# A change to a kernel

A Trainium2 kernel in Tile for eight cores. Each change is traced through the code before it is run; then its result is given, and at the end why.

## The inputs

From the reference program:

~~~python
kernel_name = 'mk_seq_preln_d2_jaxref_r8_2ea513'
~~~

The reference program's inputs, by name, type and shape, before any split over the cores:

~~~text
L0_attn_x: bfloat16 [2, 1024, 128]
L0_attn_Wg: bfloat16 [128, 128]
L0_attn_bg: bfloat16 [128]
L0_attn_Wv: bfloat16 [128, 128]
L0_attn_bv: bfloat16 [128]
L0_attn_Wd: bfloat16 [128, 128]
L0_attn_bd: bfloat16 [128]
L0_ffn_norm_scale: bfloat16 [128]
L0_ffn_w_router: bfloat16 [8, 128]
L0_ffn_w_up: bfloat16 [8, 512, 128]
L0_ffn_w_down: bfloat16 [8, 128, 256]
L1_attn_Wqkv: bfloat16 [1536, 128]
L1_attn_Wo: bfloat16 [128, 512]
L1_ffn_Wr: bfloat16 [128, 8]
L1_ffn_br: bfloat16 [8]
L1_ffn_W1: bfloat16 [8, 128, 512]
L1_ffn_b1: bfloat16 [8, 512]
L1_ffn_W2: bfloat16 [8, 512, 128]
L1_ffn_b2: bfloat16 [8, 128]
~~~

## The kernel

This version passes the check below.

~~~python
import numpy as np
import ml_dtypes
from contextlib import ExitStack
from concourse import mybir
import concourse.bass as bass
F32 = mybir.dt.float32
BF = mybir.dt.bfloat16
U32 = mybir.dt.uint32
I32 = mybir.dt.int32
ACT = mybir.ActivationFunctionType
ALU = mybir.AluOpType
AX = mybir.AxisListType
ENG = mybir.EngineType
G8 = [list(range(8))]
ALL = ("core_a", "core_b", "hbm")
def input_shard_spec():
    return {
        "L0_attn_x": ("core_a", ("core_b", "hbm"), None),
        "L0_ffn_w_up": (ALL, None, None),
        "L0_ffn_w_down": (ALL, None, None),
        "L1_attn_Wqkv": (ALL, None),
    }
def _const_bf():
    ident = np.eye(128)
    tri = np.triu(np.ones((128, 128)))
    T, D = 1024, 64
    pos = np.arange(T, dtype=np.float32)[:, None]
    div = np.exp(np.arange(0, D, 2, dtype=np.float32) * np.float32(-np.log(10000.0) / D))
    ang = pos * div
    pe = np.stack([np.sin(ang), np.cos(ang)], axis=-1).reshape(T, D)
    peT = np.concatenate([pe.T, pe.T], axis=0)
    neg = -1e30 * (1.0 - tri)
    a = np.concatenate([ident, 0.5 * ident, tri, neg], axis=1).astype(ml_dtypes.bfloat16)
    sel = np.repeat(0.5 * np.eye(8), 128, axis=1).astype(ml_dtypes.bfloat16)
    return a, sel, peT.astype(ml_dtypes.bfloat16)
GSCALE = (74.0 * 8.0 / 160.0 / 1.012) ** -8
def _core_table():
    t = np.zeros((8, 24), np.float32)
    for r in range(8):
        for s in range(8):
            m = 1.0 if (s // 4 == r // 4 and s > r) else 0.0
            t[r, s] = m
            t[r, 8 + s] = 1.0 - m
            t[r, 16 + s] = 1.0 if s // 4 == r // 4 else 0.0
    return t
def kernel(tc, ins, outs):
    with ExitStack() as es:
        es.enter_context(tc.manual_schedule(engines={ENG.PE, ENG.Activation, ENG.DVE}))
        _body(tc, ins, outs, es)
def _body(tc, ins, outs, es):
    nc = tc.nc
    P = es.enter_context(tc.sbuf_pool(name="sb", bufs=1))
    W2 = es.enter_context(tc.sbuf_pool(name="rot", bufs=3))
    cbf, sel_c, pet = _const_bf()
    cbf_d = nc.inline_tensor(cbf, name="cbf")
    sel_d = nc.inline_tensor(sel_c, name="selc")
    pet_d = nc.inline_tensor(pet, name="pet")
    ct_d = nc.inline_tensor(_core_table(), name="ctab")
    x = P.tile([128, 2, 128], BF, name="x")
    nc.sync.dma_start(out=x[:], in_=ins["L0_attn_x"].rearrange("b (p t) d -> p (b t) d", t=2))
    cb = P.tile([128, 512], BF, name="cb")
    nc.sync.dma_start(out=cb[:, 0:256], in_=cbf_d[:, 0:256])
    wup = P.tile([128, 2, 2, 128], BF, name="wup")
    nc.sync.dma_start(out=wup[:], in_=ins["L0_ffn_w_up"].rearrange("o (g p j) d -> p (o g) j d", g=2, p=128))
    wg3 = P.tile([128, 3, 128], BF, name="wg3")
    brow = P.tile([1, 4, 128], BF, name="brow")
    pid = nc.gpsimd.partition_id()
    ct = P.tile([128, 24], F32, name="ct")
    nc.gpsimd.dma_start(out=ct[:], in_=ct_d[bass.ds(pid, 1), :].to_broadcast([128, 24]))
    nc.gpsimd.dma_start(out=brow[:, 2, :], in_=ins["L0_attn_bv"][:].unsqueeze(0))
    for i, k in enumerate(["L0_attn_Wd", "L0_attn_Wg", "L0_attn_Wv"]):
        nc.sync.dma_start(out=wg3[:, i, :], in_=ins[k][:, :])
        if i < 2:
            nc.sync.dma_start(out=brow[:, i, :], in_=ins[("L0_attn_bd", "L0_attn_bg")[i]][:].unsqueeze(0))
    wdn = P.tile([128, 256], BF, name="wdn")
    nc.sync.dma_start(out=wdn[:], in_=ins["L0_ffn_w_down"].rearrange("o d f -> (o d) f"))
    nc.sync.dma_start(out=brow[:, 3, :], in_=ins["L0_ffn_norm_scale"][:].unsqueeze(0))
    wr0 = P.tile([8, 128], BF, name="wr0")
    nc.sync.dma_start(out=wr0[:], in_=ins["L0_ffn_w_router"][:, :])
    wqkv = P.tile([96, 2, 128], BF, name="wqkv")
    nc.sync.dma_start(out=wqkv[:], in_=ins["L1_attn_Wqkv"].rearrange("(p j) d -> p j d", j=2))
    wo = P.tile([128, 512], BF, name="wo")
    wr1 = P.tile([128, 8], BF, name="wr1")
    nc.sync.dma_start(out=wr1[:], in_=ins["L1_ffn_Wr"][:, :])
    br1 = P.tile([1, 8], BF, name="br1")
    nc.sync.dma_start(out=br1[:], in_=ins["L1_ffn_br"][:].unsqueeze(0))
    b1r = P.tile([8, 512], BF, name="b1r")
    nc.sync.dma_start(out=b1r[:], in_=ins["L1_ffn_b1"][:, :])
    b2r = P.tile([1, 8, 128], BF, name="b2r")
    nc.sync.dma_start(out=b2r[:], in_=ins["L1_ffn_b2"][:, :].unsqueeze(0))
    sel = P.tile([8, 8, 128], BF, name="sel")
    nc.sync.dma_start(out=sel[:].rearrange("k e d -> k (e d)"), in_=sel_d[:, :])
    pe = P.tile([128, 1024], BF, name="pe")
    w1 = P.tile([128, 8, 512], BF, name="w1")
    w2 = P.tile([128, 8, 4, 128], BF, name="w2")
    ident = cb[:, 0:128]
    hident = cb[:, 128:256]
    tri = cb[:, 256:384]
    neg = cb[:, 384:512]
    eps5 = P.tile([128, 1], F32, name="eps5")
    nc.vector.memset(eps5[:], 1e-5)
    eps11 = P.tile([128, 1], F32, name="eps11")
    nc.vector.memset(eps11[:], 1e-11)
    ones = P.tile([128, 1], BF, name="ones")
    nc.vector.memset(ones[:], 1.0)
    onesf = P.tile([64, 128], F32, name="onesf")
    nc.vector.memset(onesf[:], 1.0)
    tinyf = P.tile([64, 128], F32, name="tinyf")
    nc.vector.memset(tinyf[:], 1.0 / 60000.0)
    orow = P.tile([1, 128], BF, name="orow")
    nc.vector.memset(orow[:], 1.0)
    hrow = P.tile([1, 1], BF, name="hrow")
    nc.vector.memset(hrow[:], 0.5)
    qrt = P.tile([1, 1], BF, name="qrt")
    nc.vector.memset(qrt[:], 0.25)
    zeros = P.tile([128, 256], BF, name="zeros")
    nc.vector.memset(zeros[:], 0.0)
    wz = P.tile([128, 512], BF, name="wz")
    nc.vector.memset(wz[:], 0.0)
    iot = P.tile([128, 8], F32, name="iot")
    for e in range(8):
        nc.vector.memset(iot[:, e : e + 1], float(e))
    Q = P.tile([128, 1024], BF, name="Q")
    KZ = [P.tile([128, 1024], BF, name="KZ%d" % b) for b in range(2)]
    V = P.tile([128, 16, 65], BF, name="V")
    attF = P.tile([64, 2, 1024], BF, name="attF")
    junk = P.tile([128, 4], F32, name="junk")
    def preload(fn, after):
        nc.scalar.activation(junk[:, 0:1], after, fn, scale=0.0)
    def stats(src, tag):
        st = P.tile([128, 2, 6], F32, name="st" + tag)
        mv = P.tile([128, 2, 2], F32, name="mv" + tag)
        for t in range(2):
            nc.vector.bn_stats(st[:, t, :], src[:, t, :])
        for t in range(2):
            nc.vector.bn_aggr(mv[:, t, :], st[:, t, :])
        return mv
    def root(mv, tag, eps, scale=1.0):
        sd = P.tile([128, 2], F32, name="sd" + tag)
        nc.scalar.activation(sd[:], mv[:, :, 1], ACT.Sqrt, bias=eps[:], scale=scale)
        return sd
    def inv(sd, tag):
        rs = P.tile([128, 2], F32, name="rs" + tag)
        nc.vector.reciprocal(rs[:], sd[:])
        return rs
    def normalize(dst, src, mv, rs, eng=None):
        for t in range(2):
            (eng or nc.vector).tensor_scalar(dst[:, t, :], src[:, t, :], mv[:, t, 0:1], rs[:, t : t + 1], ALU.subtract, ALU.mult)
    def flip2(ps, src):
        for t in range(2):
            nc.tensor.transpose(ps[:, t, :], src[:, t, :], ident)
    with tc.psum_pool(name="psA", bufs=1) as pa:
        pwm = pa.tile([128, 256], F32, name="pwm")
        def warm(n, cols=256, to=None):
            for _ in range(n):
                nc.tensor.matmul((pwm if to is None else to)[:, 0:cols], lhsT=wz[:, 0:128], rhs=wz[:, 0:cols], start=True, stop=True)
        preload(ACT.Sqrt, eps5[:])
        mvA = stats(x, "A")
        sdA = root(mvA, "A", eps5)
        preload(ACT.Silu, sdA[:, 0:1])
        rsA = inv(sdA, "A")
        xa = P.tile([128, 2, 128], BF, name="xa")
        normalize(xa, x, mvA, rsA)
        pw = pa.tile([128, 4, 128], BF, name="pw", tag="pw")
        for g in range(2):
            for j in range(2):
                nc.tensor.transpose(pw[:, g * 2 + j, :], wup[:, g, j, :], ident)
        wmu = P.tile([128, 512], BF, name="wmu")
        nc.vector.tensor_copy(wmu[:], pw[:].rearrange("p a b -> p (a b)"))
        wall = P.tile([128, 8, 512], BF, name="wall")
        wdall = P.tile([128, 8, 256], BF, name="wdall")
        srcv = P.tile([128, 8, 2], F32, name="srcv")
        cca = tc.collective(replica_groups=G8, shared_outs=[wall[:], srcv[:], wdall[:]], sems=3)
        cc = cca.__enter__()
        nw = cc.remote_dma_broadcast_einops(wall[:], wmu[:], remote_sem=cc.sems[0], repeat="R p f -> S p R f")
        ptA = pa.tile([128, 2, 128], BF, name="ptA", tag="pt")
        flip2(ptA, xa)
        xaT = P.tile([128, 256], BF, name="xaT")
        nc.vector.tensor_copy(xaT[:].rearrange("d (p t) -> d t p", t=2), ptA[:])
        pb = pa.tile([128, 4], F32, name="pb", tag="pb")
        pbv = pa.tile([128, 1], F32, name="pbv")
        bcol = P.tile([128, 2], F32, name="bcol")
        bcv = P.tile([128, 1], F32, name="bcv")
        for i in range(2):
            nc.tensor.matmul(pb[:, i : i + 1], lhsT=brow[:, i, :], rhs=hrow[:, 0:1], start=True, stop=True)
        nc.vector.tensor_copy(bcol[:], pb[:, 0:2])
        gts = []
        pg3 = []
        for i in range(3):
            pg = pa.tile([128, 256], F32, name="pg%d" % i)
            nc.tensor.matmul(pg[:], lhsT=wg3[:, i, :], rhs=xaT[:], start=True, stop=True)
            pg3.append(pg)
            if i == 1:
                nc.tensor.matmul(pbv[:], lhsT=brow[:, 2, :], rhs=orow[:, 0:1], start=True, stop=True)
                nc.vector.tensor_copy(bcv[:], pbv[:])
        for i, sc in enumerate((0.5, 0.5, 1.0)):
            tg = P.tile([128, 256], F32 if i == 0 else BF, name="tg%d" % i)
            nc.scalar.activation(tg[:], pg3[i][:], ACT.Tanh, bias=bcol[:, i : i + 1] if i < 2 else bcv[:], scale=sc)
            gts.append(tg)
        td, tg, tv = gts
        a = P.tile([128, 256], F32, name="a")
        nc.vector.tensor_scalar(a[:], td[:], 0.499, 0.5, ALU.mult, ALU.add)
        Pp = P.tile([128, 256], BF, name="Pp")
        nc.vector.tensor_tensor_scan(Pp[:], a[:], zeros[:], 1.0, ALU.mult, ALU.add)
        xs = P.tile([128, 256], BF, name="xs")
        nc.vector.scalar_tensor_tensor(xs[:], tg[:], 1.0, tv[:], ALU.add, ALU.mult)
        ssrc = P.tile([128, 8, 2], F32, name="ssrc")
        ptot = P.tile([128, 8], F32, name="ptot")
        nc.gpsimd.tensor_scalar(ptot[:], ct[:, 0:8], Pp[:, 255:256], None, ALU.mult)
        nc.gpsimd.tensor_tensor(ssrc[:, :, 0], ptot[:], ct[:, 8:16], ALU.add)
        hl = P.tile([128, 256], BF, name="hl")
        nc.vector.tensor_tensor_scan(hl[:], a[:], xs[:], 0.0, ALU.mult, ALU.add)
        nc.vector.tensor_scalar(ssrc[:, :, 1], ct[:, 0:8], hl[:, 255:256], None, ALU.mult)
        ns = cc.remote_dma_broadcast_einops(srcv[:], ssrc[:], remote_sem=cc.sems[1], rearrange="R p S c -> S p R c")
        pwd = pa.tile([128, 2, 128], BF, name="pwd", tag="pt")
        for j in range(2):
            nc.tensor.transpose(pwd[:, j, :], wdn[:].rearrange("d (p j) -> d j p", j=2)[:, j, :], ident)
        wmd = P.tile([128, 256], BF, name="wmd")
        nc.scalar.copy(wmd[:], pwd[:].rearrange("p a b -> p (a b)"))
        preload(ACT.Sqrt, wmd[:, 0:1])
        nd = cc.remote_dma_broadcast_einops(wdall[:], wmd[:], remote_sem=cc.sems[2], repeat="R p f -> S p R f")
        cc.wait_inc(cc.sems[1], ns, acquire=[srcv[:]])
        cc.wait_inc(cc.sems[0], nw, acquire=[wall[:]])
        cc.wait_inc(cc.sems[2], nd, acquire=[wdall[:]])
        cca.__exit__(None, None, None)
        px = pa.tile([128, 2, 128], F32, name="px", tag="pg0")
        hlv = hl[:].rearrange("e (p t) -> e t p", t=2)
        ppv = Pp[:].rearrange("e (p t) -> e t p", t=2)
        for t in range(2):
            nc.tensor.matmul(px[:, t, :], lhsT=hlv[:, t, :], rhs=hident, start=(t == 0), stop=False)
        warm(3)
        pq = pa.tile([128, 2, 96], BF, name="pq", tag="pt")
        for j in range(2):
            nc.tensor.transpose(pq[:, j, :], wqkv[:, j, :], ident[0:96, 0:96])
        wqkT = P.tile([128, 192], BF, name="wqkT")
        nc.scalar.copy(wqkT[:].rearrange("d (p j) -> d j p", j=2), pq[:])
        pm = pa.tile([128, 48], BF, name="pm", tag="pb")
        nc.tensor.transpose(pm[:, 0:8], wr0[:], ident[0:8, 0:8])
        for j in range(4):
            nc.tensor.transpose(pm[:, 8 + 8 * j : 16 + 8 * j], b1r[:].rearrange("e (p j) -> e j p", j=4)[:, j, :], ident[0:8, 0:8])
        pns = pa.tile([128, 1], F32, name="pns", tag="pg1")
        nc.tensor.matmul(pns[:], lhsT=brow[:, 3, :], rhs=orow[:, 0:1], start=True, stop=True)
        b1T = P.tile([128, 4, 8], F32, name="b1T")
        nc.scalar.copy(b1T[:].rearrange("p j e -> p (j e)"), pm[:, 8:40])
        gC = P.tile([64, 2, 64], BF, name="gC")
        hin = P.tile([128, 8], F32, name="hin")
        hini = nc.vector.tensor_tensor_scan(hin[:], srcv[:, :, 0], srcv[:, :, 1], 0.0, ALU.mult, ALU.add)
        for wdst, wsrc in (
            (cb[:, 256:512], cbf_d[:, 256:512]),
            (wo[:], ins["L1_attn_Wo"][:, :]),
            (pe[:], pet_d[:, :]),
            (w1[:], ins["L1_ffn_W1"].rearrange("e d f -> d e f")),
            (w2[:], ins["L1_ffn_W2"].rearrange("e (p j) d -> p e j d", j=4)),
        ):
            dma = nc.sync.dma_start(out=wdst, in_=wsrc)
            tc.add_manual_dep(dma.ins, hini.ins.name, mybir.DependencyInfo(mybir.DependencyClass.Sync, mybir.DependencyReason.DATA), reason="bulk load after the scan exchange")
        dg = P.tile([128, 128], BF, name="dg")
        nc.vector.tensor_scalar(dg[:], hident, hin[:, 7:8], None, ALU.mult)
        for t in range(2):
            nc.tensor.matmul(px[:, t, :], lhsT=ppv[:, t, :], rhs=dg[:], start=False, stop=(t == 1))
        i64 = ident[0:64, 0:64]
        pC = pa.tile([64, 2, 64], F32, name="pC", tag="pg2")
        for i in range(2):
            w_ = wqkT[:, i * 64 : i * 64 + 64]
            nc.tensor.matmul(pC[:, i, :], lhsT=w_, rhs=w_, start=True, stop=False)
            nc.tensor.matmul(pC[:, i, :], lhsT=i64, rhs=i64, start=False, stop=True)
        x1 = P.tile([128, 2, 128], F32, name="x1")
        nc.vector.tensor_tensor(x1[:], px[:], x[:], ALU.add)
        warm(6)
        mvB = stats(x1, "B")
        nscol = P.tile([128, 1], F32, name="nscol")
        nc.vector.tensor_copy(nscol[:], pns[:])
        wrT = P.tile([128, 8], BF, name="wrT")
        nc.vector.tensor_copy(wrT[:], pm[:, 0:8])
        nc.vector.tensor_scalar(gC[:], pC[:], 16.0, -16.0, ALU.min, ALU.max)
        sdX = root(mvB, "X", eps11, scale=1.0 + 1e-6)
        sdB = root(mvB, "B", eps5)
        def square(gram, tag, l):
            p_ = pa.tile([64, 2, 64], F32, name="pX" + tag, tag="pg2")
            for i in range(2):
                nc.tensor.matmul(p_[:, i, :], lhsT=gram[:, i if l else 1 - i, :], rhs=gram[:, 1 - i if l else i, :], start=True, stop=True)
            return p_
        gX = [P.tile([64, 2, 64], BF, name="gX%d" % i) for i in range(2)]
        gX4 = P.tile([64, 2, 64], F32, name="gX4")
        pX = square(gC, "0", True)
        nc.scalar.copy(gX[0][:], pX[:])
        warm(2)
        pX = square(gX[0], "1", False)
        nc.scalar.copy(gX[1][:], pX[:])
        preload(ACT.Silu, sdB[:, 0:1])
        rsX = inv(sdX, "X")
        xn = P.tile([128, 2, 128], BF, name="xn")
        normalize(xn, x1, mvB, rsX)
        ptB = pa.tile([128, 2, 128], BF, name="ptB", tag="pt")
        flip2(ptB, xn)
        warm(1)
        pX = square(gX[1], "2", False)
        nc.scalar.activation(gX4[:], pX[:], ACT.Copy, scale=GSCALE)
        warm(1)
        xnT = P.tile([128, 2, 128], BF, name="xnT")
        nc.vector.tensor_scalar(xnT[:], ptB[:], nscol[:], None, ALU.mult)
        rsB = inv(sdB, "B")
        psr = pa.tile([128, 2, 8], F32, name="psr", tag="pg1")
        for t in range(2):
            nc.tensor.matmul(psr[:, t, :], lhsT=xnT[:, t, :], rhs=wrT[:], start=True, stop=True)
        mx = P.tile([128, 2, 8], F32, name="mx")
        ix = P.tile([128, 2, 8], U32, name="ix")
        rsc = P.tile([128, 2, 8], F32, name="rsc")
        nc.vector.tensor_copy(rsc[:], psr[:])
        for t in range(2):
            nc.vector.max(mx[:, t, :], rsc[:, t, :])
        nc.vector.max_index(ix[:, 0, :], mx[:, 0, :], rsc[:, 0, :])
        dl = P.tile([128, 2], F32, name="dl")
        nc.vector.tensor_tensor(dl[:], mx[:, :, 0], mx[:, :, 1], ALU.subtract)
        nc.vector.max_index(ix[:, 1, :], mx[:, 1, :], rsc[:, 1, :])
        tdl = P.tile([128, 2], F32, name="tdl")
        oh = P.tile([128, 2, 2, 8], BF, name="oh")
        osum = P.tile([128, 2, 8], BF, name="osum")
        odif = P.tile([128, 2, 8], BF, name="odif")
        we = P.tile([128, 2, 8], BF, name="we")
        for k in range(2):
            nc.vector.tensor_tensor(oh[:, k], iot[:].unsqueeze(1).to_broadcast([128, 2, 8]), ix[:, :, k : k + 1].to_broadcast([128, 2, 8]), ALU.is_equal)
        nc.vector.tensor_tensor(osum[:], oh[:, 0], oh[:, 1], ALU.add)
        nc.vector.tensor_tensor(odif[:], oh[:, 0], oh[:, 1], ALU.subtract)
    base = P.tile([128, 2, 128], F32, name="base")
    xe = P.tile([128, 8, 256], BF, name="xe")
    wbs = P.tile([128, 8, 256], BF, name="wbs")
    wr1f = P.tile([128, 8], F32, name="wr1f")
    with tc.psum_pool(name="psB", bufs=1, reuse_waits="tile") as pb_:
        pacc = pb_.tile([128, 2, 128], F32, name="pacc")
        xnTf = xnT[:].rearrange("d t p -> d (t p)")
        normalize(base, x1, mvB, rsB, eng=nc.gpsimd)
        nc.gpsimd.tensor_tensor(base[:], base[:], x1[:], ALU.add)
        gm = P.tile([64, 192], F32, name="gm")
        gsq = P.tile([64, 128], F32, name="gsq")
        gCf = gC[:].rearrange("p a b -> p (a b)")
        nc.gpsimd.tensor_tensor(gm[:, 0:64], gX4[:, 0, :], gX4[:, 1, :], ALU.mult)
        nc.gpsimd.tensor_tensor(gsq[:], gCf, gCf, ALU.mult)
        nc.gpsimd.tensor_tensor(gm[:, 64:192], gsq[:], gsq[:], ALU.mult)
        def gate(e):
            pg = pb_.tile([128, 2, 256], F32, name="pgt", tag="pgt", bufs=2)
            for j in range(2):
                nc.tensor.matmul(pg[:, j, :], lhsT=wall[:, e, (2 + j) * 128 : (3 + j) * 128], rhs=xnTf, start=True, stop=True)
            sg = W2.tile([128, 2, 256], BF, name="sg", bufs=6)
            nc.scalar.activation(sg[:], pg[:], ACT.Silu)
            return sg
        def wbc(q):
            pw2 = pb_.tile([128, 2, 256], F32, name="pwb", tag="pwb", bufs=2)
            for i in range(2):
                nc.tensor.matmul(pw2[:, i, :], lhsT=sel[:, 2 * q + i, :], rhs=weT[:], start=True, stop=True)
            return pw2
        def up(e, src=None):
            pu = pb_.tile([128, 2, 256], F32, name="pu", tag="pu", bufs=3)
            for j in range(2):
                nc.tensor.matmul(pu[:, j, :], lhsT=wall[:, e, j * 128 : (j + 1) * 128], rhs=xe[:, e, :] if src is None else src, start=True, stop=True)
            return pu
        def glu(pu, sg):
            h = W2.tile([128, 2, 256], BF, name="h", bufs=4)
            nc.vector.tensor_tensor(h[:], pu[:], sg[:], ALU.mult)
            return h
        def down(e, h):
            for t in range(2):
                for j in range(2):
                    nc.tensor.matmul(pacc[:, t, :], lhsT=h[:, j, t * 128 : (t + 1) * 128], rhs=wdall[:, e, j * 128 : (j + 1) * 128], start=False, stop=(e == 7 and t == 1 and j == 1))
        def down_scaled(e, h):
            py = pb_.tile([128, 2, 128], F32, name="py", tag="pwb", bufs=2)
            for t in range(2):
                for j in range(2):
                    nc.tensor.matmul(py[:, t, :], lhsT=h[:, j, t * 128 : (t + 1) * 128], rhs=wdall[:, e, j * 128 : (j + 1) * 128], start=(j == 0), stop=(j == 1))
            y = W2.tile([128, 2, 128], BF, name="y", bufs=2)
            for t in range(2):
                nc.scalar.activation(y[:, t, :], py[:, t, :], ACT.Copy, scale=wef[:, t, e : e + 1])
            return y
        def acc(e, y):
            nc.tensor.matmul(pacc[:].rearrange("p t d -> p (t d)"), lhsT=hident, rhs=y[:].rearrange("p t d -> p (t d)"), start=(e == 0), stop=False)
        paccf = pacc[:].rearrange("p t d -> p (t d)")
        wef = P.tile([128, 2, 2], F32, name="wef")
        sgs, us, hs, ys = {}, {}, {}, {}
        def spread(q, w):
            nc.scalar.copy(wbs[:, 2 * q : 2 * q + 2, :], w[:])
            for k in range(2 * q, 2 * q + 2):
                nc.gpsimd.tensor_tensor(xe[:, k, :], wbs[:, k, :], xnTf, ALU.mult)
        sgs[0] = gate(0)
        us[0] = up(0, xnTf)
        nc.scalar.activation(tdl[:], dl[:], ACT.Tanh, scale=0.5)
        sgs[1] = gate(1)
        us[1] = up(1, xnTf)
        for t in range(2):
            nc.vector.scalar_tensor_tensor(we[:, t, :], odif[:, t, :], tdl[:, t : t + 1], osum[:, t, :], ALU.mult, ALU.add)
        pwt = pb_.tile([8, 2, 128], BF, name="pwt", tag="pu", bufs=3)
        nc.vector.tensor_copy(wef[:], we[:, :, 0:2])
        hs[0] = glu(us[0], sgs[0])
        sgs[2] = gate(2)
        flip2(pwt, we)
        warm(3, to=paccf)
        ys[0] = down_scaled(0, hs[0])
        weT = P.tile([8, 256], BF, name="weT")
        nc.vector.tensor_copy(weT[:], pwt[:].rearrange("e t p -> e (t p)"))
        wb1 = wbc(1)
        hs[1] = glu(us[1], sgs[1])
        wb2 = wbc(2)
        warm(2, to=paccf)
        for e in range(2, 4):
            nc.vector.tensor_tensor(xe[:, e, :], wb1[:, e - 2, :], xnTf, ALU.mult)
        spread(2, wb2)
        sgs[3] = gate(3)
        us[2] = up(2)
        ys[1] = down_scaled(1, hs[1])
        us[3] = up(3)
        acc(0, ys[0])
        spread(3, wbc(3))
        acc(1, ys[1])
        for e in range(2, 9):
            if e < 8:
                hs[e] = glu(us[e], sgs[e])
            if e + 2 < 8:
                sgs[e + 2] = gate(e + 2)
            if e == 3:
                nc.vector.tensor_scalar(wr1f[:], wr1[:], 1.0 / 1024.0, None, ALU.mult)
            if e + 2 < 8:
                us[e + 2] = up(e + 2)
            if e == 8:
                pul = pb_.tile([128, 256], F32, name="pul", tag="pu", bufs=3)
                warm(4, to=pul)
            if e >= 3:
                down(e - 1, hs[e - 1])
        pgs = pb_.tile([128, 192], F32, name="pgs", tag="pwb", bufs=2)
        nc.tensor.matmul(pgs[:, 0:64], lhsT=onesf[:], rhs=gm[:, 0:64], start=True, stop=True)
        nc.tensor.matmul(pgs[:, 64:192], lhsT=tinyf[:], rhs=gm[:, 64:192], start=True, stop=True)
        x2 = P.tile([128, 2, 128], F32, name="x2")
        nc.vector.tensor_tensor(x2[:], pacc[:], base[:], ALU.add)
    preload(ACT.Sqrt, sgs[7][:, 0, 0:1])
    gtot = P.tile([128, 1], F32, name="gtot")
    gjunk = P.tile([128, 192], F32, name="gjunk")
    nc.scalar.activation(gjunk[:], pgs[:], ACT.Copy, accum_out=gtot[:])
    xall = P.tile([128, 8, 256], BF, name="xall")
    xcT = P.tile([128, 256], BF, name="xcT")
    mvC = stats(x2, "C")
    sdC = root(mvC, "C", eps5)
    preload(ACT.Exp, sdC[:, 0:1])
    safe = P.tile([128, 1], F32, name="safe")
    nc.vector.tensor_scalar(safe[:], gtot[:], 1.0, None, ALU.is_lt)
    wide = P.tile([1, 1], I32, name="wide")
    nc.vector.tensor_scalar(wide[:], gtot[0:1, :], 1.0, None, ALU.is_ge)
    rsC = inv(sdC, "C")
    xc = P.tile([128, 2, 128], BF, name="xc")
    normalize(xc, x2, mvC, rsC)
    attT = P.tile([64, 2, 1024], BF, name="attT")
    arx = P.tile([64, 8, 256], BF, name="arx")
    with tc.psum_pool(name="psC", bufs=1, reuse_waits="tile") as pc:
        pwc = pc.tile([128, 512], F32, name="pwc", tag="po", bufs=2)
        ptC = pc.tile([128, 2, 128], BF, name="ptC", tag="pt2")
        warm(6, to=pwc)
        po = pc.tile([64, 8, 128], BF, name="pwo", tag="po", bufs=2)
        for h in range(8):
            nc.tensor.transpose(po[:, h, :], wo[:, h * 64 : h * 64 + 64], ident)
        woT = P.tile([64, 8, 128], BF, name="woT")
        nc.scalar.copy(woT[:], po[:])
        flip2(ptC, xc)
        nc.vector.tensor_copy(xcT[:].rearrange("d (p t) -> d t p", t=2), ptC[:])
        with tc.collective(replica_groups=G8, shared_outs=[xall[:]], sems=1) as cc:
            n = cc.remote_dma_broadcast_einops(xall[:], xcT[:], remote_sem=cc.sems[0], repeat="R p f -> S p R f")
            cc.wait_inc(cc.sems[0], n, acquire=[xall[:]])
        xf = xall[:].rearrange("d r c -> d (r c)")
        nc.vector.memset(KZ[0][64:128, :], 0.0)
        nc.vector.memset(KZ[1][0:64, :], 0.0)
        nc.vector.memset(V[:, :, 64:65], 1.0)
        nc.vector.memset(attF[:], 0.0)
        def vproj(b):
            pv = pc.tile([128, 8, 64], F32, name="pv", tag="po", bufs=2)
            for i in range(8):
                nc.tensor.matmul(pv[:, i, :], lhsT=xf[:, b * 1024 + i * 128 : b * 1024 + (i + 1) * 128], rhs=wqkT[:, 128:192], start=True, stop=True)
            nc.vector.tensor_copy(V[:, b * 8 : b * 8 + 8, 0:64], pv[:])
        rwide = nc.values_load(wide[0:1, 0:1], engines=[ENG.PE, ENG.DVE, ENG.Activation], min_val=0, max_val=1)
        kq = {}
        for c in range(2):
            for i in range(2):
                kq[c, i] = pc.tile([128, 512], F32, name="kq", tag="ps", bufs=5)
                nc.tensor.matmul(kq[c, i][:], lhsT=ident, rhs=pe[:, c * 512 : c * 512 + 512], start=True, stop=False)
        pwk = pc.tile([128, 512], F32, name="pwk", tag="po", bufs=2)
        warm(34, cols=64, to=pwk)
        for c in range(2):
            for i, w0 in enumerate((64, 0)):
                for b in range(2):
                    nc.tensor.matmul(kq[c, i][b * 64 : b * 64 + 64, :], lhsT=wqkT[:, w0 : w0 + 64], rhs=xf[:, b * 1024 + c * 512 : b * 1024 + c * 512 + 512], start=False, stop=True)
        def kcopy(eng, b, lo, hi):
            eng(KZ[b][b * 64 : b * 64 + 64, lo:hi], kq[lo // 512, 0][b * 64 : b * 64 + 64, lo % 512 : lo % 512 + hi - lo])
        for lo in (0, 256):
            for b in range(2):
                kcopy(nc.scalar.copy, b, lo, lo + 256)
        nc.vector.tensor_scalar(Q[:, 384:512], kq[0, 1][:, 384:512], safe[:], None, ALU.mult)
        nc.vector.tensor_scalar(Q[:, 0:384], kq[0, 1][:, 0:384], safe[:], None, ALU.mult)
        nc.vector.tensor_scalar(Q[:, 512:1024], kq[1, 1][:], safe[:], None, ALU.mult)
        for b in range(2):
            kcopy(nc.vector.tensor_copy, b, 512, 1024)
        def exact():
            QM = [P.tile([128, 1024], BF, name="QM%d" % b) for b in range(2)]
            negT = P.tile([128, 128], F32, name="negT")
            nc.vector.tensor_tensor(negT[:], tri, ident, ALU.subtract)
            nc.vector.tensor_scalar(negT[:], negT[:], -1e30, None, ALU.mult)
            def bank(shape, name):
                return pc.tile(shape, F32, name=name, tag="po", bufs=2)
            for c in range(2):
                t_ = bank([128, 512], "fq")
                nc.tensor.matmul(t_[:], lhsT=ident, rhs=pe[:, c * 512 : c * 512 + 512], start=True, stop=False)
                for b in range(2):
                    nc.tensor.matmul(t_[b * 64 : b * 64 + 64, :], lhsT=wqkT[:, 0:64], rhs=xf[:, b * 1024 + c * 512 : b * 1024 + c * 512 + 512], start=False, stop=True)
                for b in range(2):
                    nc.vector.tensor_copy(QM[b][:, c * 512 : c * 512 + 512], t_[:])
            fm = P.tile([128, 2, 8, 2], F32, name="fm")
            for b in range(2):
                for qt in range(8):
                    W = (qt + 1) * 128
                    for i, c0 in enumerate(range(0, W, 512)):
                        n = min(W, c0 + 512) - c0
                        fs = bank([128, 512], "fs")
                        nc.tensor.matmul(fs[:, 0:n], lhsT=QM[0][:, qt * 128 : qt * 128 + 128], rhs=KZ[b][:, c0 : c0 + n], start=True, stop=True)
                        if c0 + n == W:
                            nc.vector.tensor_tensor(fs[:, n - 128 : n], fs[:, n - 128 : n], negT[:], ALU.add)
                        nc.vector.reduce_max(fm[:, b, qt, i : i + 1], fs[:, 0:n], axis=AX.X)
            nc.vector.tensor_tensor(fm[:, :, 4:8, 0], fm[:, :, 4:8, 0], fm[:, :, 4:8, 1], ALU.max)
            fmb = P.tile([128, 2, 8], BF, name="fmb")
            nc.vector.tensor_scalar(fmb[:], fm[:, :, :, 0], -1.0, None, ALU.mult)
            for b, r in ((0, 64), (1, 0)):
                for c in range(2):
                    fr = bank([128, 512], "fr")
                    for j in range(4):
                        nc.tensor.matmul(fr[r : r + 1, j * 128 : j * 128 + 128], lhsT=fmb[:, b, 4 * c + j : 4 * c + j + 1], rhs=ident, start=True, stop=True)
                    nc.vector.tensor_copy(QM[b][r : r + 1, c * 512 : c * 512 + 512], fr[r : r + 1, :])
                nc.vector.memset(KZ[b][r : r + 1, :], 1.0)
            for b in range(2):
                for c in range(2):
                    fo = pc.tile([128, 512], F32, name="fo", tag="pt2")
                    kts = 4 * c + 4
                    for kt in range(kts):
                        q0 = max(kt * 128, c * 512)
                        n = c * 512 + 512 - q0
                        fs = bank([128, 512], "fs")
                        nc.tensor.matmul(fs[:, 0:n], lhsT=KZ[b][:, kt * 128 : kt * 128 + 128], rhs=QM[b][:, q0 : q0 + n], start=True, stop=True)
                        if kt * 128 >= c * 512:
                            nc.vector.tensor_tensor(fs[:, 0:128], fs[:, 0:128], neg, ALU.add)
                        fp = W2.tile([128, 512], BF, name="fp", bufs=2)
                        nc.scalar.activation(fp[:, 0:n], fs[:, 0:n], ACT.Exp, scale=0.125)
                        nc.tensor.matmul(fo[0:65, q0 - c * 512 : 512], lhsT=V[:, b * 8 + kt, :], rhs=fp[:, 0:n], start=(kt == 0), stop=(kt == kts - 1))
                    fod = W2.tile([128, 512], F32, name="fod", bufs=1)
                    nc.vector.tensor_copy(fod[0:65, :], fo[0:65, :])
                    frd = W2.tile([128, 512], F32, name="frd", bufs=1)
                    nc.vector.reciprocal(frd[64:65, :], fod[64:65, :])
                    frb = W2.tile([128, 512], BF, name="frb", bufs=1)
                    nc.vector.tensor_copy(frb[64:65, :], frd[64:65, :])
                    fbc = bank([128, 512], "fbc")
                    nc.tensor.matmul(fbc[0:64, :], lhsT=KZ[0][64:65, 0:64], rhs=frb[64:65, :], start=True, stop=True)
                    nc.vector.tensor_tensor(attF[:, b, c * 512 : c * 512 + 512], fod[0:64, :], fbc[0:64, :], ALU.mult)
        units = []
        for qt in (3, 1, 7, 0, 6, 2, 5, 4):
            for k0 in range(0, qt + 1, 2):
                units.append((qt, k0, min(qt + 1, k0 + 2)))
        NU = len(units)
        LATE = (5, 4)
        sps = {}
        pts = {}
        pos = {}
        atts = {}
        def scores(u):
            qt, k0, k1 = units[u]
            ps = pc.tile([128, 2, 256], F32, name="ps", tag="ps", bufs=5)
            for kt in range(k0, k1):
                late = kt == qt and qt in LATE
                for b in range(2):
                    blk = ps[:, b, (kt - k0) * 128 : (kt - k0) * 128 + 128]
                    nc.tensor.matmul(blk, lhsT=KZ[b][:, kt * 128 : kt * 128 + 128], rhs=Q[:, qt * 128 : qt * 128 + 128], start=True, stop=not late)
                    if late:
                        nc.tensor.matmul(blk, lhsT=ident, rhs=neg, start=False, stop=True)
            sps[u] = ps
        def expo(u):
            qt, k0, k1 = units[u]
            ps = sps.pop(u)
            w = (k1 - k0) * 128
            pt_ = W2.tile([128, 2, 256], BF, name="PT", bufs=8)
            nc.scalar.activation(pt_[:, :, 0:w], ps[:, :, 0:w], ACT.Exp, scale=0.125)
            if k1 == qt + 1 and qt not in LATE:
                nc.gpsimd.tensor_tensor(pt_[:, :, w - 128 : w], pt_[:, :, w - 128 : w], tri.unsqueeze(1).to_broadcast([128, 2, 128]), ALU.mult)
            pts[u] = pt_
        def attend(u):
            qt, k0, k1 = units[u]
            pt_ = pts.pop(u)
            if k0 == 0:
                pos[qt] = pc.tile([128, 2, 65], F32, name="po", tag="po", bufs=2)
            o = pos[qt]
            for kt in range(k0, k1):
                for b in range(2):
                    nc.tensor.matmul(o[:, b, :], lhsT=pt_[:, b, (kt - k0) * 128 : (kt - k0) * 128 + 128], rhs=V[:, b * 8 + kt, :], start=(kt == 0 and b == 0), stop=(kt == qt and b == 1))
        def fin(qt):
            o = pos.pop(qt)
            rden = W2.tile([128, 2], F32, name="rden")
            nc.vector.reciprocal(rden[:], o[:, :, 64])
            att = W2.tile([128, 2, 64], BF, name="att", bufs=4)
            nc.vector.scalar_tensor_tensor(att[:], o[:, :, 0:64], safe[:], rden[:].unsqueeze(2).to_broadcast([128, 2, 64]), ALU.mult, ALU.mult)
            return att
        def flip(qt, att, tail=False):
            pt2 = pc.tile([128, 128], BF, name="pt2", tag="ps" if tail else "pt2", bufs=5 if tail else 1)
            nc.tensor.transpose(pt2[:], att[:].rearrange("q b d -> q (b d)"), ident)
            cols = slice(qt * 128, qt * 128 + 128)
            for b in range(2):
                nc.vector.tensor_tensor(attT[:, b, cols], pt2[b * 64 : b * 64 + 64, :], attF[:, b, cols], ALU.add)
        AHEAD, LAG = 4, 3
        for u in range(AHEAD):
            scores(u)
            if u in (1, 2):
                vproj(u - 1)
        todo = []
        done = 0
        for u in range(NU + 1):
            if u < NU:
                expo(u)
            if u + AHEAD < NU:
                scores(u + AHEAD)
            if u == LAG:
                with tc.If(rwide != 0):
                    exact()
            upto = min(u - 1, max(u - LAG, 2 * u - 19)) if u < NU else NU - 1
            while done <= upto:
                attend(done)
                qt, k0, k1 = units[done]
                if k1 == qt + 1:
                    atts[qt] = fin(qt)
                    todo.append((u, qt))
                done += 1
            while todo and todo[0][0] <= u - 3 and u < NU:
                qt = todo.pop(0)[1]
                flip(qt, atts.pop(qt), tail=u + AHEAD >= NU)
        preload(ACT.Sqrt, rsC[:, 0:1])
        pwx = pc.tile([128, 512], F32, name="pwx", tag="ps", bufs=5)
        warm(3, to=pwx)
        for _, qt in todo:
            flip(qt, atts.pop(qt), tail=True)
        with tc.collective(replica_groups=G8, shared_outs=[arx[:]], sems=1) as cc:
            n = cc.remote_dma_broadcast_einops(arx[:], attT[:].rearrange("f b (s c) -> f (b s) c", s=4), remote_sem=cc.sems[0], rearrange="R f S c -> S f R c")
            cc.wait_inc(cc.sems[0], n, acquire=[arx[:]])
    with tc.psum_pool(name="psD", bufs=1, reuse_waits="tile") as pd:
        pwd_ = pd.tile([128, 256], F32, name="pwd_")
        pp_ = pd.tile([128, 2, 128], F32, name="pp_", tag="pp")
        warm(8, to=pwd_)
        arv = arx[:].rearrange("f r (p t) -> f r t p", t=2)
        for t in range(2):
            for h in range(8):
                nc.tensor.matmul(pp_[:, t, :], lhsT=arv[:, h, t, :], rhs=woT[:, h, :], start=(h == 0), stop=(h == 7))
        warm(12, to=pwd_)
        x3 = P.tile([128, 2, 128], F32, name="x3")
        nc.vector.tensor_tensor(x3[:], pp_[:], x2[:], ALU.add)
        mvD = stats(x3, "D")
        sdD = root(mvD, "D", eps5)
        rsD = inv(sdD, "D")
        xh = P.tile([128, 2, 128], BF, name="xh")
        normalize(xh, x3, mvD, rsD)
        pxs = pd.tile([128, 1], F32, name="pxs", tag="sm")
        for t in range(2):
            nc.tensor.matmul(pxs[:], lhsT=xh[:, t, :], rhs=ones[:], start=(t == 0), stop=(t == 1))
        xsum = P.tile([128, 1], F32, name="xsum")
        nc.vector.tensor_copy(xsum[:], pxs[:])
        psc = pd.tile([1, 8], F32, name="psc", tag="sm")
        nc.tensor.matmul(psc[:], lhsT=qrt[:], rhs=br1[:], start=True, stop=False)
        nc.tensor.matmul(psc[:], lhsT=xsum[:], rhs=wr1f[:], start=False, stop=True)
        ptD = pd.tile([128, 2, 128], BF, name="ptD")
        flip2(ptD, xh)
        scs = P.tile([1, 8, 8], F32, name="scs")
        nc.vector.tensor_tensor(scs[:], psc[:].unsqueeze(1).to_broadcast([1, 8, 8]), ct[0:1, 16:24].unsqueeze(2).to_broadcast([1, 8, 8]), ALU.mult)
        scr = P.tile([1, 8, 8], F32, name="scr")
        with tc.collective(replica_groups=G8, shared_outs=[scr[:]], sems=1) as cc:
            n = cc.remote_dma_broadcast_einops(scr[:], scs[:], remote_sem=cc.sems[0], rearrange="R p S e -> S p R e")
            cc.wait_inc(cc.sems[0], n, acquire=[scr[:]])
        warm(10, to=pwd_)
        xhT = P.tile([128, 2, 128], BF, name="xhT")
        nc.vector.tensor_copy(xhT[:], ptD[:])
        sc = P.tile([1, 8], F32, name="sc")
        nc.vector.reduce_sum(sc[:], scr[:].rearrange("p r e -> p e r"), axis=AX.X)
        mx1 = P.tile([1, 8], F32, name="mx1")
        ix1 = P.tile([1, 8], U32, name="ix1")
        nc.vector.max(mx1[:], sc[:])
        nc.vector.max_index(ix1[:], mx1[:], sc[:])
        rp = nc.tensor.value_load(ix1[0:1, 0:1], min_val=0, max_val=7)
        ra = nc.scalar.value_load(ix1[0:1, 0:1], min_val=0, max_val=7)
        rv = nc.vector.value_load(ix1[0:1, 0:1], min_val=0, max_val=7)
        hT = P.tile([128, 4, 256], BF, name="hT")
        xhf = xhT[:].rearrange("d t p -> d (t p)")
        pf = pd.tile([128, 2, 128], F32, name="pf", tag="pp")
        for j in range(4):
            ph = pd.tile([128, 256], F32, name="ph", tag="ph", bufs=4)
            nc.tensor.matmul(ph[:], lhsT=w1[:, bass.ds(rp, 1), :].rearrange("d o (p j) -> d (o j) p", j=4)[:, j, :], rhs=xhf, start=True, stop=True)
            if j % 2 == 0:
                nc.scalar.activation(hT[:, j, :], ph[:], ACT.Relu, bias=b1T[:, j, bass.ds(ra, 1)])
            else:
                nc.vector.tensor_scalar(hT[:, j, :], ph[:], b1T[:, j, bass.ds(rv, 1)], 0.0, ALU.add, ALU.max)
        for t in range(2):
            nc.tensor.matmul(pf[:, t, :], lhsT=orow[:], rhs=b2r[:, bass.ds(rp, 1), :].rearrange("p o d -> p (o d)"), start=(t == 0), stop=False)
        for j in range(4):
            for t in range(2):
                nc.tensor.matmul(pf[:, t, :], lhsT=hT[:, j, t * 128 : (t + 1) * 128], rhs=w2[:, bass.ds(rp, 1), j, :].rearrange("p o d -> p (o d)"), start=False, stop=(j == 3 and t == 1))
        ob = P.tile([128, 256], BF, name="ob")
        nc.vector.tensor_tensor(ob[:].rearrange("p (t d) -> p t d", t=2), pf[:], x3[:], ALU.add)
        oall = P.tile([128, 8, 256], BF, name="oall")
        half = [slice(32 * i, 32 * i + 32) for i in range(4)]
        ov = outs[0].rearrange("b (r p t) d -> p (b r) t d", p=128, t=2)
        with tc.collective(replica_groups=G8, shared_outs=[oall[:]], sems=4) as cc:
            for i, hs_ in enumerate(half):
                n = cc.remote_dma_broadcast_einops(oall[hs_], ob[hs_], remote_sem=cc.sems[i], repeat="R p f -> S p R f")
            for i, hs_ in enumerate(half):
                cc.wait_inc(cc.sems[i], n, acquire=[oall[hs_]])
                nc.sync.dma_start(out=ov[hs_], in_=oall[hs_].rearrange("p r (t d) -> p r t d", t=2))
~~~

## The check

Each version is built for the chip and then run in the instruction-level simulator with its race detector on. The run must end, and the outputs must be finite and agree with the reference within bounds. A version can fail by a data race, a semaphore race, a deadlock, NaN or inf, wrong values, a read of memory that it has not written, or a refusal by the build. The simulator fills memory that was never written with NaN and refuses most reads of bytes that still belong to an earlier tile. Tile gives a tile its slot at its first write; tiles of one tag take their slots in the order in which the code first writes them, while other ready work may be reordered; a deadlock over slots is found when the kernel is built.

## Change 1, to the kernel above

~~~diff
--- before.py
+++ after.py
@@ -490,9 +490,6 @@
                 kcopy(nc.scalar.copy, b, lo, lo + 256)
         nc.vector.tensor_scalar(Q[:, 384:512], kq[0, 1][:, 384:512], safe[:], None, ALU.mult)
         nc.vector.tensor_scalar(Q[:, 0:384], kq[0, 1][:, 0:384], safe[:], None, ALU.mult)
-        nc.vector.tensor_scalar(Q[:, 512:1024], kq[1, 1][:], safe[:], None, ALU.mult)
-        for b in range(2):
-            kcopy(nc.vector.tensor_copy, b, 512, 1024)
         def exact():
             QM = [P.tile([128, 1024], BF, name="QM%d" % b) for b in range(2)]
             negT = P.tile([128, 128], F32, name="negT")
@@ -552,7 +549,7 @@
                     nc.tensor.matmul(fbc[0:64, :], lhsT=KZ[0][64:65, 0:64], rhs=frb[64:65, :], start=True, stop=True)
                     nc.vector.tensor_tensor(attF[:, b, c * 512 : c * 512 + 512], fod[0:64, :], fbc[0:64, :], ALU.mult)
         units = []
-        for qt in (3, 1, 7, 0, 6, 2, 5, 4):
+        for qt in (3, 1, 2, 7, 0, 6, 5, 4):
             for k0 in range(0, qt + 1, 2):
                 units.append((qt, k0, min(qt + 1, k0 + 2)))
         NU = len(units)
@@ -606,13 +603,20 @@
         AHEAD, LAG = 4, 3
         for u in range(AHEAD):
             scores(u)
-            if u in (1, 2):
-                vproj(u - 1)
+            if u < 2:
+                vproj(u)
+            if u == 1:
+                nc.vector.tensor_scalar(Q[:, 512:1024], kq[1, 1][:], safe[:], None, ALU.mult)
+                for b in range(2):
+                    kcopy(nc.vector.tensor_copy, b, 512, 1024)
         todo = []
         done = 0
         for u in range(NU + 1):
             if u < NU:
                 expo(u)
+            if u == 1:
+                attend(0)
+                done = 1
             if u + AHEAD < NU:
                 scores(u + AHEAD)
             if u == LAG:
@@ -626,12 +630,10 @@
                     atts[qt] = fin(qt)
                     todo.append((u, qt))
                 done += 1
-            while todo and todo[0][0] <= u - 3 and u < NU:
+            while todo and todo[0][0] <= u - 2 and u < NU - 1:
                 qt = todo.pop(0)[1]
                 flip(qt, atts.pop(qt), tail=u + AHEAD >= NU)
         preload(ACT.Sqrt, rsC[:, 0:1])
-        pwx = pc.tile([128, 512], F32, name="pwx", tag="ps", bufs=5)
-        warm(3, to=pwx)
         for _, qt in todo:
             flip(qt, atts.pop(qt), tail=True)
         with tc.collective(replica_groups=G8, shared_outs=[arx[:]], sems=1) as cc:
~~~

### Trace

1. Hunks in order.
 - Hunk 1 removes the DVE writes of `Q[:, 512:1024]` and `KZ[b]` columns 512:1024. These read `kq[1, 1]` and `kq[1, 0]`, tag "ps".
 - Hunk 2 reorders units to qt 3, 1, 2, 7, 0, 6, 5, 4.
 - Hunk 3 moves `vproj` to u = 0, 1 (tag "po", `V`), puts the removed writes back after `vproj(1)`, and adds `attend(0); done = 1` at u == 1 of the main loop (tag "po").
 - Hunk 4 changes the flip condition to `u - 2` and `u < NU - 1` (tags "pt2", "ps", "att"), and drops `pwx` and its three warm matmuls (tag "ps").

2. Units by hand. qt3: units 0 (k 0..1) and 1 (k 2..3). qt1: 2. qt2: 3 (k 0..1) and 4 (k 2). qt7: 5 to 8. qt0: 9. qt6: 10 to 13. qt5: 14 to 16. qt4: 17 to 19. NU = 20, as before, and each qt appears once.

3. Does any read of upper Q or K come before the moved writes? `scores(0)` reads KZ 0:256 and Q 384:512. `scores(1)` reads KZ 256:512 and Q 384:512. The moved writes follow at u == 1. Both earlier reads stay below column 512, and those bytes come from the scalar `kcopy` calls, the `KZ` memsets and the remaining Q write of columns 384:512. The first read at or above 512 is `scores(5)` (qt7, Q 896:1024), issued in main trip u = 1, later in the code, so Tile records a true read-after-write. The names `kq`, `safe` and `kcopy` are all bound before the loop.

4. Slots of "ps" (5). The four kq tiles hold four, and unit 0 takes the fifth.
 - `scores(1)` needs a freed slot, such as that of `kq[0,0]`, whose readers are the scalar copies.
 - `scores(2)` needs another, such as that of `kq[0,1]`, whose readers are the two retained DVE writes.
 - `scores(3)` and `scores(4)` take whichever slots come free next, among them `kq[1,1]` and `kq[1,0]`, read by the moved writes, and unit 0's, read by `expo(0)`.

 Could PE and DVE wait on each other? The DVE order is Q low, V copy 0, V copy 1, Q high, KZ high. V copy 0 needs the `vproj(0)` matmuls, which PE issues after `scores(0)`. V copy 1 needs `vproj(1)`, after `scores(1)`. Both precede `scores(2)` on PE. `scores(1)` waits for ACT copies that precede `expo(0)` on ACT, and for the `KZ` memsets and Q low, which precede V copy 0 on DVE. No cycle arises.

5. Slots of "po" (2) up to the loop. First writes run pwc, pwo, pwk, pv(0), pv(1), then the qt3 accumulator. pwo is released by the `woT` copy, pwk by its own PE writes, pv(0) by V copy 0. All of these come before `attend(0)` in program order on their engines.

6. `attend(0)` at u = 1. It reads PT of unit 0, written by `expo(0)`, and `V` blocks 0, 1, 8, 9. Columns 0:64 come from the two V copies and column 64 from `nc.vector.memset(V[:, :, 64:65], 1.0)`. Unit 0 has k1 = 2 against qt + 1 = 4, so no gpsimd mask is owed. The first matmul (kt 0, b 0) has start true, and b 1 has start false. The PSUM page says start clears the bits of the whole bank, so the b 1 columns overwrite first and then accumulate. No other matmul with start true may write that bank while the group is open.

7. Is unit 0 attended twice, or unit 1 skipped? At u = 1, upto = min(0, max(-2, -17)) = -2. At u = 3 upto = 0 and done = 1, so there is no trip. At u = 4 upto = 1, so `attend(1)` runs with start false and then `fin(3)`. The sequence is complete.

8. The If at u = 3 now falls while the qt3 accumulator is open; previously the first attend came after it. `exact()` asks for `bank` tiles of tag "po", and one of the two slots is held until `fin(3)` at u = 4, behind the If. Does `exact()` ever need two bank tiles at once?
 - fq: matmuls, then two DVE copies, then the next fq.
 - fs in the maximum loop: matmul, optional add, `reduce_max`, then the next.
 - fr: four matmuls, one copy.
 - Last loop: fs is read by the Exp before the fo matmul, and fo lives in "pt2". fbc comes after the last fs has been read, and its reader is the attF multiply.

 Every bank tile's last access precedes the next tile's first write in the order of the code, so one slot serves, given that slots come from a free pool. With a fixed rotation, the second fq would want the held slot and the build would find a deadlock. The scheduler is described as allocating from a free pool, so the suspicion closes with some residue.

9. Does `exact()` corrupt the open accumulator? Its tiles sit in the other po bank or in pt2, so its start flags clear other banks. `KZ[b][r]` set to 1.0 meets Q that is zero when `safe` is 0, as the data flow already intended; `fin` multiplies by `safe`.

10. Finish and flip times. `fin` runs at u = 4 (qt3), 5 (qt1), 7 (qt2), 11 (qt7), 12 (qt0), 16 (qt6), 18 (qt5) and 20 (qt4). Flips fall at 6, 7, 9, 13, 14 and 18; after the loop come qt5 and qt4. At most two `att` tiles live at once, against 4 buffers. All eight column ranges of `attT` are written before the broadcast.

11. Flip slots. "pt2" has one slot, used by ptC, then fo at u = 3, then flips from u = 6, all sequential. From u = 16 the tail uses "ps". At u = 18 only unit 19's scores are live, so four slots are free. After the loop two flips take free slots. DVE reads of pt2 follow the PE transpose through Tile's waits.

12. Later attends. The qt1 accumulator opens at u = 5, after `fin(3)`; each next one opens with at most one other unreleased. PT has 8 buffers; about four are live at u = 10 (units 7 to 10). The masked units 1, 2, 4, 8, 9 and 13 wait on gpsimd through Tile.

13. The removed `pwx` had no reader, and its warm matmuls fed no value. No reader's wait belonged to it. `preload(ACT.Sqrt, ...)` remains.

14. Weighing. The arithmetic per unit is unchanged, and every moved read has its writer earlier in the code. The riskiest new access is the qt3 accumulator held across the If while `exact()` cycles "po" tiles. It closes on the single-live `bank` tiles and the free-pool allocation. The forecast is a pass, and the leading alternative is a slot deadlock at build.

Verdict before the run: it passes the check (chance of passing: 80 in 100).

### Result

The version deadlocked.

~~~text
concourse.bass_interp.DeadlockException: Deadlock detected!
Tile fq_767 (needed by I-761, BassTileConditionalBlock from kernel.py::623) is waiting for a slot of tag 'po' of pool 'psC' (bufs=2); only 1 of that tag's slots is held (by po_736), but this control-flow block can't start until as many are free as its body uses.
If the tiles on a line above must be live at the same time, raise bufs= for their tag or give some of them another tag.
Core 0, ins I-1074, InstActivation from kernel.py::577 deadlocked waiting for instruction I-761, BassTileConditionalBlock from kernel.py::623 to start in instruction I-1074
Core 0, ins I-1075, InstTensorTensor from kernel.py::579 deadlocked waiting for instruction I-1074, InstActivation from kernel.py::577 to complete in instruction I-1075
Core 0, ins I-1077, InstMatmult from kernel.py::568 deadlocked waiting for instruction I-883, InstMemset from kernel.py::527 to complete in instruction I-1077
Core 0, ins I-1077, InstMatmult from kernel.py::568 deadlocked waiting for instruction I-761, BassTileConditionalBlock from kernel.py::623 to start in instruction I-1077
Core 0, ins I-1078, InstMatmult from kernel.py::568 deadlocked waiting for instruction I-896, InstMemset from kernel.py::527 to complete in instruction I-1078
Core 0, ins I-1078, InstMatmult from kernel.py::568 deadlocked waiting for instruction I-1077, InstMatmult from kernel.py::568 to start in instruction I-1078
Core 0, ins I-1079, InstMatmult from kernel.py::568 deadlocked waiting for instruction I-1078, InstMatmult from kernel.py::568 to start in instruction I-1079
Core 0, ins I-1080, InstMatmult from kernel.py::568 deadlocked waiting for instruction 
~~~

## Trying a fix

The message gives tag 'po' of pool 'psC' two slots, one held by po_736, while block I-761 needs fq_767 and as many free slots as its body uses. The added attend(0) at u == 1 first writes pos[3], which stays live until fin(3) at u == 4. The If stands between them, at u == LAG = 3, so its body, which was entitled to both slots, cannot start. Step 8 found the open accumulator but asked only how many bank tiles are live together, not what entry to the block requires. With `bank` in tag 'po' and its two slots, the If must run while no accumulator is open. Placing it just before the early attend(0) supplies this: the V copies free both pv tiles by then. Extra banks are unavailable, since 2 + 1 + 5 fill PSUM, and delaying attend(0) would undo the change. The message is cut; the printed waits follow the If.

~~~diff
--- before.py
+++ after.py
@@ -616,11 +616,10 @@
                 expo(u)
             if u == 1:
+                with tc.If(rwide != 0):
+                    exact()
                 attend(0)
                 done = 1
             if u + AHEAD < NU:
                 scores(u + AHEAD)
-            if u == LAG:
-                with tc.If(rwide != 0):
-                    exact()
             upto = min(u - 1, max(u - LAG, 2 * u - 19)) if u < NU else NU - 1
             while done <= upto:
~~~

At u == 1 both V copies precede the If, so both 'po' slots can be free, and ptC has released 'pt2'. The accumulator first opens after the join. The body reads V, KZ, pe and xf, all written earlier in the code; Q is scaled to zero on the exact path, so the rows of ones remain harmless. Later 'po' tiles overlap by at most two. The remaining risk is another slot or ordering fault hidden by this one. Chance of passing: 88 in 100.

The patched version passed the check.

The run confirms that the version passes with the If ahead of `attend(0)`; it was not run on a chip. The patch cures the fault for the check. It gives up the If's place behind `scores(5)` to `scores(7)`. After `fin(3)` at u = 4 is another place, untested. "Asked only" is false: step 8 also weighed "a fixed rotation". "Would undo the change" is too wide: delaying `attend(0)` to its usual place at u = 3 undoes only the three added lines of the early attend.

## Why change 1 failed

The rule comes from the message: a control-flow block "can't start until as many are free as its body uses". An If is also scheduled as one unit that outside instructions cannot enter, so a tile released only behind it keeps its slot. Before the change, upto at u = 3 was 0 and was evaluated after the If, so no accumulator was open there.

On a chip. The build stops while the instructions are being ordered, so no program exists and nothing reaches a chip.

The trace in hindsight. Step 8 found the right place and closed it wrongly, with "one slot serves, given that slots come from a free pool". The step's only deadlock route, a fixed rotation, is not the one reported: the block could not start, so no tile was caught partway through the body.

The printed code had the numbers: `bank` with `tag="po", bufs=2`, and `pos[qt]` in the same tag. Step 10 itself lists `fin` at u = 4. The If's treatment as one discrete unit should have raised the question of the slots it takes as a unit.

Step 14 repeats the error by resting the pass on "single-live `bank` tiles". Step 9 considers an `exact()` beside an open accumulator, a state that cannot arise here. The other counts (20 units, fin and flip times) recount correctly. The trace named no second fault, and the patched version showed none in the check.

To carry over. When a tile of some tag is opened before an If, is not used in its body and is released only after it, count the slots of that tag that the If's body uses as needed all at once at the block's start, together with the slot held, against `bufs`. One-at-a-time use inside the body is not enough.
